# Router gate of the second feed-forward layer: evacuating the projected gate columns on ScalarE instead of VectorE, with the related semaphore counts

A Trainium2 kernel in raw Bass, reviewed for correctness before it was run.

## The reference

~~~python
import numpy as np
import jax
import jax.numpy as jnp
def _softmax(x, axis=-1):
    return jax.nn.softmax(x, axis=axis)
def _gelu(x):
    return jax.nn.gelu(x, approximate=True)
def _silu(x):
    return jax.nn.silu(x)
def _sigmoid(x):
    return jax.nn.sigmoid(x)
def _layernorm(x, axis=-1, eps=1e-05):
    m = jnp.mean(x, axis=axis, keepdims=True)
    v = jnp.var(x, axis=axis, keepdims=True)
    return (x - m) / jnp.sqrt(v + eps)
def _scatter_add(tgt, idx, src, axis=0):
    return tgt.at[idx].add(src)
def _segment_sum(src, seg, n):
    return jax.ops.segment_sum(src, seg, n)
kernel_name = 'mk_macaron_d1_jaxref_r8_f735e7'
def setup_inputs(seed: int=0):
    np.random.seed(seed)
    _w = jnp.asarray
    def _L0_attn_setup():
        import jax, jax.numpy as jnp
        import numpy as np
        D_MODEL = 128
        N_HEADS = 16
        D_HEAD = D_MODEL // N_HEADS
        EPS = 1e-06
        B, N = (1, 256)
        def _phi(x):
            return jax.nn.elu(x) + 1.0
        def _split_heads(y, b, n):
            return y.reshape(b, n, N_HEADS, D_HEAD).transpose(0, 2, 1, 3)
        key = jax.random.key(seed)
        ks = jax.random.split(key, 10)
        s = 1.0 / np.sqrt(D_MODEL)
        return {'x': jax.random.normal(ks[0], (B, N, D_MODEL), dtype=jnp.float32), 'mask': jnp.tril(jnp.ones((N, N), dtype=bool)), 'Wq': jax.random.normal(ks[1], (D_MODEL, D_MODEL), dtype=jnp.float32) * s, 'bq': jax.random.normal(ks[2], (D_MODEL,), dtype=jnp.float32) * s, 'Wk': jax.random.normal(ks[3], (D_MODEL, D_MODEL), dtype=jnp.float32) * s, 'bk': jax.random.normal(ks[4], (D_MODEL,), dtype=jnp.float32) * s, 'Wv': jax.random.normal(ks[5], (D_MODEL, D_MODEL), dtype=jnp.float32) * s, 'bv': jax.random.normal(ks[6], (D_MODEL,), dtype=jnp.float32) * s, 'Wo': jax.random.normal(ks[7], (D_MODEL, D_MODEL), dtype=jnp.float32) * s, 'bo': jax.random.normal(ks[8], (D_MODEL,), dtype=jnp.float32) * s}
    _L0_attn_in = _L0_attn_setup()
    def _L0_ffn_setup():
        import jax, jax.numpy as jnp
        import numpy as np
        NUM_EXPERTS = 8
        TOP_K = 2
        B, S, D, DF = (4, 256, 128, 512)
        key = jax.random.key(seed)
        ks = jax.random.split(key, 5)
        scale_in = 1.0 / np.sqrt(D)
        scale_ff = 1.0 / np.sqrt(DF)
        return {'x': jax.random.normal(ks[0], (B, S, D), dtype=jnp.float32), 'Wg': jax.random.normal(ks[1], (D, NUM_EXPERTS), dtype=jnp.float32) * scale_in, 'W1': jax.random.normal(ks[2], (NUM_EXPERTS, D, DF), dtype=jnp.float32) * scale_in, 'b1': jnp.zeros((NUM_EXPERTS, DF), dtype=jnp.float32), 'W2': jax.random.normal(ks[3], (NUM_EXPERTS, DF, D), dtype=jnp.float32) * scale_ff, 'b2': jnp.zeros((NUM_EXPERTS, D), dtype=jnp.float32)}
    _L0_ffn_in = _L0_ffn_setup()
    _d = {'L0_attn_x': _L0_attn_in['x'], 'L0_attn_mask': _L0_attn_in['mask'], 'L0_attn_Wq': _L0_attn_in['Wq'], 'L0_attn_bq': _L0_attn_in['bq'], 'L0_attn_Wk': _L0_attn_in['Wk'], 'L0_attn_bk': _L0_attn_in['bk'], 'L0_attn_Wv': _L0_attn_in['Wv'], 'L0_attn_bv': _L0_attn_in['bv'], 'L0_attn_Wo': _L0_attn_in['Wo'], 'L0_attn_bo': _L0_attn_in['bo'], 'L0_ffn_Wg': _L0_ffn_in['Wg'], 'L0_ffn_W1': _L0_ffn_in['W1'], 'L0_ffn_b1': _L0_ffn_in['b1'], 'L0_ffn_W2': _L0_ffn_in['W2'], 'L0_ffn_b2': _L0_ffn_in['b2']}
    _x0 = _d['L0_attn_x']
    _d['L0_attn_x'] = jax.random.normal(jax.random.fold_in(jax.random.key(seed), 1), (1, 2048, 128), dtype=_x0.dtype)
    del _x0
    return _d
def reference(L0_attn_x, L0_attn_mask, L0_attn_Wq, L0_attn_bq, L0_attn_Wk, L0_attn_bk, L0_attn_Wv, L0_attn_bv, L0_attn_Wo, L0_attn_bo, L0_ffn_Wg, L0_ffn_W1, L0_ffn_b1, L0_ffn_W2, L0_ffn_b2):
    def _L0_attn_ref(x, mask, Wq, bq, Wk, bk, Wv, bv, Wo, bo):
        import jax, jax.numpy as jnp
        import numpy as np
        D_MODEL = 128
        N_HEADS = 16
        D_HEAD = D_MODEL // N_HEADS
        EPS = 1e-06
        B, N = (1, 256)
        def _phi(x):
            return jax.nn.elu(x) + 1.0
        def _split_heads(y, b, n):
            return y.reshape(b, n, N_HEADS, D_HEAD).transpose(0, 2, 1, 3)
        b, n, _ = x.shape
        q = _phi(_split_heads(x @ Wq.T + bq, b, n))
        k = _phi(_split_heads(x @ Wk.T + bk, b, n))
        v = _split_heads(x @ Wv.T + bv, b, n)
        kv = jnp.einsum('bhnd,bhne->bhnde', k, v)
        kv_prefix = jnp.cumsum(kv, axis=2)
        k_prefix = jnp.cumsum(k, axis=2)
        numer = jnp.einsum('bhnd,bhnde->bhne', q, kv_prefix)
        denom = jnp.einsum('bhnd,bhnd->bhn', q, k_prefix)[..., None]
        out_heads = numer / (denom + EPS)
        merged = out_heads.transpose(0, 2, 1, 3).reshape(b, n, D_MODEL)
        return merged @ Wo.T + bo
    def _L0_ffn_ref(x, Wg, W1, b1, W2, b2):
        import jax, jax.numpy as jnp
        import numpy as np
        NUM_EXPERTS = 8
        TOP_K = 2
        B, S, D, DF = (4, 256, 128, 512)
        gate_logits = jnp.einsum('bsd,de->bse', x, Wg)
        top_w, top_i = jax.lax.top_k(gate_logits, TOP_K)
        top_w = jax.nn.softmax(top_w.astype(jnp.float32), axis=-1).astype(x.dtype)
        onehot = jax.nn.one_hot(top_i, NUM_EXPERTS, dtype=x.dtype)
        w_per_expert = jnp.einsum('bske,bsk->bse', onehot, top_w)
        results = jnp.zeros_like(x)
        for i in range(NUM_EXPERTS):
            h = jax.nn.gelu(jnp.einsum('bsd,df->bsf', x, W1[i]) + b1[i])
            out_i = jnp.einsum('bsf,fd->bsd', h, W2[i]) + b2[i]
            results = results + w_per_expert[..., i:i + 1] * out_i
        return results
    x = L0_attn_x
    x = x + 0.5 * _L0_ffn_ref(_layernorm(x, axis=-1), L0_ffn_Wg, L0_ffn_W1, L0_ffn_b1, L0_ffn_W2, L0_ffn_b2)
    x = x + _L0_attn_ref(_layernorm(x, axis=-1), L0_attn_mask, L0_attn_Wq, L0_attn_bq, L0_attn_Wk, L0_attn_bk, L0_attn_Wv, L0_attn_bv, L0_attn_Wo, L0_attn_bo)
    x = x + 0.5 * _L0_ffn_ref(_layernorm(x, axis=-1), L0_ffn_Wg, L0_ffn_W1, L0_ffn_b1, L0_ffn_W2, L0_ffn_b2)
    return x
_drawn_inputs = setup_inputs
def setup_inputs(seed=0):
    import zlib
    import numpy as np
    out = dict(_drawn_inputs(seed))
    spreads = {'L0_ffn_b1': (0.0, 0.1), 'L0_ffn_b2': (0.0, 0.1)}
    factors = {'L0_attn_bq': 22.089, 'L0_attn_bk': 26.072, 'L0_attn_Wq': 3.116}
    for name, (base, spread) in spreads.items():
        noise = np.random.default_rng([zlib.crc32(name.encode()), seed]).standard_normal(out[name].shape)
        drawn = base * np.exp(spread * noise) if base else spread * noise
        out[name] = jnp.asarray(drawn.astype(out[name].dtype))
    for name, factor in factors.items():
        out[name] = (out[name] * factor).astype(out[name].dtype)
    return out
~~~

## The kernel before

This version passed the check below.

Parts that the change does not touch are left out, as marked.

~~~python
from contextlib import ExitStack
import concourse.bass as bass
from concourse import mybir
F32 = mybir.dt.float32
F32R = mybir.dt.float32r
BF16 = mybir.dt.bfloat16
F16 = mybir.dt.float16
I32 = mybir.dt.int32
U32 = mybir.dt.uint32
ALU = mybir.AluOpType
ACT = mybir.ActivationFunctionType
AX = mybir.AxisListType
P = 128
RING = 3
def at_least(eng, sem, value):
    if isinstance(value, int) and value <= 0:
        return
    eng.wait_ge(sem, value)
def macaron_kernel(nc, x_d, xT_d, Wa, ba, Wg, W1b, W2, b2, out_d):
    D, T = xT_d.shape
    E, DF = W2.shape[0], W2.shape[1]
    H, DH = 16, D // 16
    NT = T // P
    FC = DF // P
    TOPK = 2
    NL = TOPK * T // P
    NS = NL + E - 1
    QD = 3 * D
    VE = DH + 1
    LN_EPS, ATT_EPS = 1e-5, 1e-6
    CH = 4
    WARM_GATE = (4, 5)
    ACT_NORMS = 11
    ACT_STORE = 2
    WARM_COUNTS, WARM_HOTS, WARM_INVERSE, WARM_EXPERTS, WARM_PREFIX = 8, 4, 4, 4, 8
    NC = NT // CH
    KT = TOPK * NT
    HOT_GROUPS = ((("v", 16, 24), ("v", 0, 8), ("v", 8, 16), ("v", 24, 29), ("v", 29, 32)),
                  (("a", 21, 26), ("v", 0, 8), ("v", 8, 15), ("a", 26, 32), ("v", 15, 19), ("v", 19, 21)))
    HOTS = [[(a, b) for who, a, b in g if who == "v"] for g in HOT_GROUPS]
    ACT_HOTS = [[(a, b) for who, a, b in g if who == "a"] for g in HOT_GROUPS]
    WEIGHTS = 6
    PLACES = 2
    TURNS = 2
    BEHIND = 1
    AHEAD = 4
    ACTS = 3
    ITEM_STEPS = 22
    LAG = 22
    LANDED = 4
    EARLY = T // P // 4 - 1
    assert D == P and NS % RING == 0 and WEIGHTS % RING == 0 and WEIGHTS % ACTS == 0 and T & (T - 1) == 0
    with ExitStack() as ctx:
        def sb(name, shape, dt=F32):
            return ctx.enter_context(nc.sbuf_tensor(name, shape, dt))
        def sem(name):
            return ctx.enter_context(nc.semaphore(name))
        banks = ctx.enter_context(nc.psum_tensor("banks", [P, 8, 512], F32))
        ident = sb("ident", [P, P])
        blank = sb("blank", [P, 4 * P], BF16)
        tri = sb("tri", [P, P])
        strict_bf = sb("strict_bf", [P, P], BF16)
        ones_bf = sb("ones_bf", [P, P], BF16)
        per_feature = sb("per_feature", [1, P])
        center = sb("center", [P, P])
        before = sb("before", [P, E, E])
        upto = sb("upto", [P, E, E])
        head_mask = sb("head_mask", [P, VE, H])
        slot_no = sb("slot_no", [P, NS])
        lane_no = sb("lane_no", [P, P], F16)
        token_no = sb("token_no", [P, NT, NL], F16)
        own_lane = sb("own_lane", [P, TOPK])
        w2 = sb("w2", [P, E * DF])
        w1b = sb("w1b", [P, WEIGHTS, DF + FC])
        b2_blk = sb("b2_blk", [P, CH * P])
        wg = sb("wg", [P, E])
        wg_mid = sb("wg_mid", [P, E + 1])
        w_attn = sb("w_attn", [P, QD + P + E])
        turned_w = sb("turned_w", [P, 2, P])
        gate_bo = sb("gate_bo", [P, E])
        x_gate = sb("x_gate", [P, NT, E])
        std_2 = sb("std_2", [P, NT])
        gate = sb("gate", [P, NT, E])
        bias = sb("bias", [1, QD + P])
        w_fold = sb("w_fold", [P, QD + E + P])
        x = sb("x", [P, NT, P])
        rows_sb = sb("rows_sb", [P, 2 * NT * P])
        xn = rows_sb[:, 0:NT * P].rearrange("p (t d) -> p t d", d=P)
        xnT = rows_sb[:, NT * P:]
        xgT = rows_sb
        neg_mean = sb("neg_mean", [P, NT])
        spread = sb("spread", [P, NT])
        stats = sb("stats", [P, NT, 6])
        m_sum = sb("m_sum", [P, NT])
        m_dif = sb("m_dif", [P, NT])
        v_sum = sb("v_sum", [P, NT])
        v_dif = sb("v_dif", [P, NT])
        mean = sb("mean", [P, NT])
        var = sb("var", [P, NT])
        std = sb("std", [P, NT])
        minus_half = sb("minus_half", [P, NT])
        rstd = sb("rstd", [P, NT])
        shift = sb("shift", [P, NT])
        halves_3 = sb("halves_3", [P, CH, 2])
        apart_3 = sb("apart_3", [P, CH])
        apart_quarter_3 = sb("apart_quarter_3", [P, CH])
        var_3 = sb("var_3", [P, CH])
        halves_scale = sb("halves_scale", [P, CH, 2])
        quarter = sb("quarter", [P, CH])
        eps = sb("eps", [P, CH])
        rstd_3 = sb("rstd_3", [P, NT])
        shift_3 = sb("shift_3", [P, NT])
        logit = sb("logit", [P, NT, E])
        beats = sb("beats", [P, NT, E, E - 1])
        rank = sb("rank", [P, NT, E])
# ... lines 116 to 187 left out
        merged = sb("merged", [P, 2, P])
        mT = sb("mT", [P, 2, P])
        xn_rows = [nc.dram_tensor(f"xn_rows{f}", [T, D], F32).ap() for f in range(2)]
        y_rows = [nc.dram_tensor(f"y_rows{f}", [TOPK * T, D], F32).ap() for f in range(2)]
        x_in = [sem(f"x_in{c}") for c in range(NC)]
        wg_in, w2_in, b2_in, attn_in = map(sem, ("wg_in", "w2_in", "b2_in", "attn_in"))
        w1b_in = [sem(f"w1b_in{r}") for r in range(WEIGHTS)]
        experts_ready, expert_w_ready = sem("experts_ready"), sem("expert_w_ready")
        w_all_ready, w_allT_ps, w_allT_sb = map(
            sem, ("w_all_ready", "w_allT_ps", "w_allT_sb"))
        half_ready, diag_ready, mix_ps, x_mid = map(sem, ("half_ready", "diag_ready", "mix_ps", "x_mid"))
        const_step, consts, blank_ready = sem("const_step"), sem("consts"), sem("blank_ready")
        center_ready, fold_ps, fold_sb, bo_added = map(sem, ("center_ready", "fold_ps", "fold_sb", "bo_added"))
        shift_step = sem("shift_step")
        dve_step = sem("dve_step")
        spread_ready, std_ready, shift_ready = sem("spread_ready"), sem("std_ready"), sem("shift_ready")
        xT_in = [sem(f"xT_in{c}") for c in range(NC)]
        mean_ready, rstd_ready, mid_sb = sem("mean_ready"), sem("rstd_ready"), sem("mid_sb")
        xn_pool = sem("xn_pool")
        xn_ready, xn_stored = sem("xn_ready"), sem("xn_stored")
        xnT_ps, xnT_sb, logits_ps = sem("xnT_ps"), sem("xnT_sb"), sem("logits_ps")
        chosen_ready, counts_ps, before_ps = sem("chosen_ready"), sem("counts_ps"), sem("before_ps")
        stats_ready = sem("stats_ready")
        att_var, att_rstd, ln3_root, ln3_step, ln3_ready = map(
            sem, ("att_var", "att_rstd", "ln3_root", "ln3_step", "ln3_ready"))
        hi_ready, ranks_ready, gap_step = map(sem, ("hi_ready", "ranks_ready", "gap_step"))
        inter_ps = sem("inter_ps")
        turned_ps, turned_sb, gate_w_ps, gate_w_sb = map(sem, ("turned_ps", "turned_sb", "gate_w_ps", "gate_w_sb"))
        gate_sb = sem("gate_sb")
        val_ready, hot_ready, back_ps = sem("val_ready"), sem("hot_ready"), sem("back_ps")
        table_ready, pair_ready = sem("table_ready"), sem("pair_ready")
        lo_ready, off_ready, act_hot_ready = sem("lo_ready"), sem("off_ready"), sem("act_hot_ready")
        gap_ready, gap_exp_ready = sem("gap_ready"), sem("gap_exp_ready")
        gathered = [sem(f"gathered{n}") for n in range(NL)]
        scattered = [sem(f"scattered{r}") for r in range(LANDED)]
        last_ready, landed_ready = sem("last_ready"), sem("landed_ready")
        xg_ps, xg_sb, h_ps, h_gelu = map(sem, ("xg_ps", "xg_sb", "h_ps", "h_gelu"))
        y_ps, y_sb = map(sem, ("y_ps", "y_sb"))
        y_loaded = [sem(f"y_loaded{c}") for c in range(NC)]
        xa_sb, xa_ps, xaT_sb, qkv_ps = map(sem, ("xa_sb", "xa_ps", "xaT_sb", "qkv_ps"))
        neg_sb, exp_sb, v_sb, phi_sb = map(sem, ("neg_sb", "exp_sb", "v_sb", "phi_sb"))
        qT_ps, qT_sb, kv_sb, prefix_ps = map(sem, ("qT_ps", "qT_sb", "kv_sb", "prefix_ps"))
        state_ps, state_sb, raw_sb = map(sem, ("state_ps", "state_sb", "raw_sb"))
        prod_sb, local_sb, inter_sb, rden_sb = map(sem, ("prod_sb", "local_sb", "inter_sb", "rden_sb"))
        merged_sb, m_ps, mT_sb, proj_ps, x_attn = map(sem, ("merged_sb", "m_ps", "mT_sb", "proj_ps", "x_attn"))
        x_final, out_stored = sem("x_final"), sem("out_stored")
        item_step, tiles_ready, zeroed = sem("item_step"), sem("tiles_ready"), sem("zeroed")
        def xg_bank(n): return banks[:, n % TURNS, 0:P]
        def turned(i):
            return min(i + 3 + min(max(i, 0) // 3, AHEAD - 2), NL)
        def y_bank(r): return banks[:, 5 + r, 0:P]
        def h_bank(r): return banks[:, 2 + r, :]
        w_allT_bank = banks[:, 7, 0:P]
        def mix_bank(c): return banks[:, (1, 2, 0, 3)[c], :]
        PARTS = (((0, NT // 2), (NT // 2, NT)), ((0, NT - 2), (NT - 2, NT)))
        def logit_bank(k):
            return banks[:, (6, 0)[k], 0:NT * (E + 1)]
# ... lines 245 to 253 left out
        inter_bank = banks[:, 3, 0:H * VE]
        proj_bank, m_bank = banks[:, 6, 0:P + E], banks[:, 6, 2 * P:3 * P]
        state_bank = banks[:, 7, 0:H * VE]
        def uses(r, ring, n):
# ... lines 258 to 314 left out
        def _(pool):
# ... lines 316 to 360 left out
            def logit_gap(f):
                pool.wait_ge(ranks_ready, TOPK * (f + 1))
                both = logit[:, :, :].unsqueeze(1).to_broadcast([P, TOPK, NT, E])
                g.tensor_tensor(won[:, :, :, :], is_rank[:, :, :, :], both, ALU.mult).then_inc(gap_step, 1)
                pool.wait_ge(gap_step, 5 * f + 1)
# ... lines 366 to 416 left out
            def outer(i):
# ... lines 418 to 420 left out
                at_least(pool, prefix_ps, i - 1)
                k4 = qk[:, r, P:2 * P].rearrange("p (h d) -> p h d", h=H).unsqueeze(1).to_broadcast([P, DH, H, DH])
                v4 = vx[:, r, 0:DH, :].unsqueeze(3).to_broadcast([P, DH, H, DH])
                o4 = kv[:, r, :, :].rearrange("p e (h d) -> p e h d", h=H)
                g.tensor_tensor(o4, k4, v4, ALU.mult).then_inc(kv_sb, 1)
# ... lines 426 to 446 left out
            def add_bo(j):
                pool.wait_ge(xa_sb, 2 * j + 2)
                x2 = x[:, 2 * j:2 * j + 2, :]
                g.tensor_tensor(x2, x2, w_fold[:, QD + E:].unsqueeze(1).to_broadcast([P, 2, P]), ALU.add).then_inc(bo_added, 1)
            def own_heads(i):
                pool.wait_ge(raw_sb, i + 1)
# ... lines 453 to 475 left out
        def _(act):
            s = nc.scalar
            def ffn(f):
                if f == 0:
                    act.wait_ge(center_ready, 1)
                    s.activation(warm[:, f, 2:3], eps[:, 0:1], ACT.Sqrt)
                    act.wait_ge(fold_ps, 1)
                    s.copy(wg_mid[:, 0:E], banks[:, 1, 0:E]).then_inc(mid_sb, 1)
                    for t in range(NT):
                        if t % CH == 0:
# ... lines 486 to 510 left out
                if f == 0:
                    act.wait_ge(fold_ps, 2)
                    s.copy(w_fold[:, 0:QD], banks[:, 4, 0:QD]).then_inc(fold_sb, 1)
                    s.copy(w_fold[:, QD:QD + E], wg_mid[:, 0:E]).then_inc(fold_sb, 1)
                    s.copy(w_fold[:, QD + E:], banks[:, 4, QD:]).then_inc(fold_sb, 1)
                s.activation(warm[:, f, 0:1], tri[:, 0:1], ACT.Exp)
                def rows(n):
                    act.wait_ge(xg_ps, NL * f + n + 1)
                    s.copy(xgT[:, n * P:(n + 1) * P], xg_bank(n)).then_inc(xg_sb, 1)
                def gap_weight():
                    act.wait_ge(gap_ready, f + 1)
# ... lines 522 to 525 left out
                if f == 0:
                    act.wait_ge(turned_ps, 2)
                    s.copy(turned_w[:, :, :].rearrange("p a n -> p (a n)"), turned_bank).then_inc(turned_sb, 1)
                    act.wait_ge(gate_w_ps, 2)
                    s.copy(w_attn[:, QD + P:], gate_w_bank[:, 0:E]).then_inc(gate_w_sb, 1)
                    s.copy(gate_bo[:, :], gate_w_bank[:, E:2 * E]).then_inc(gate_w_sb, 1)
                rows(0)
                def step(i):
# ... lines 534 to 545 left out
                act.wait_ge(w_allT_ps, f + 1)
                s.copy(w_allT[:, :], w_allT_bank).then_inc(w_allT_sb, 1)
                step(1)
                step(2)
# ... lines 550 to 562 left out
            def norm(i):
                if i % CH == 0:
                    act.wait_ge(shift_ready, i // CH + 1)
                at_least(act, xa_ps, i - 1)
                s.activation(xa[:, i % 2, :], x[:, i, :], ACT.Identity,
                             bias=shift[:, i:i + 1], scale=rstd[:, i:i + 1]).then_inc(xa_sb, 1)
            def earlier(i):
                act.wait_ge(inter_ps, i + 1)
                at_least(act, local_sb, i)
                s.copy(terms[:, 0:DH, :, DH], inter_bank[:, 0:DH * H].rearrange("p (e h) -> p e h", h=H)).then_inc(inter_sb, 1)
                s.activation(terms[:, DH, :, DH], inter_bank[:, DH * H:], ACT.Identity, bias=att_eps[:, :]).then_inc(inter_sb, 1)
            def pre(i):
                r = i % 2
                act.wait_ge(xa_ps, i + 1)
                at_least(act, qkv_ps, i - 1)
                s.copy(xaT[:, r, :], xa_bank).then_inc(xaT_sb, 1)
                if i >= 2:
                    earlier(i - 2)
                act.wait_ge(qkv_ps, i + 1)
                at_least(act, exp_sb, i - 1)
                s.activation(neg[:, r, :], qkv_bank[:, 0:2 * P], ACT.Relu, scale=-1.0).then_inc(neg_sb, 1)
                at_least(act, kv_sb, i - 1)
                at_least(act, state_ps, i - 1)
                s.copy(vx[:, r, 0:DH, :], qkv_bank[:, 2 * P:QD].rearrange("p (h d) -> p d h", h=H)).then_inc(v_sb, 1)
                s.activation(x_gate[:, i, :], qkv_bank[:, QD:], ACT.Copy, scale=std_2[:, i:i + 1]).then_inc(gate_sb, 1)
                act.wait_ge(neg_sb, i + 1)
                at_least(act, phi_sb, i - 1)
                s.activation(expo[:, r, :], neg[:, r, :], ACT.Exp, scale=-1.0).then_inc(exp_sb, 1)
            def post(i):
                act.wait_ge(m_ps, i + 1)
                at_least(act, proj_ps, i - 1)
                s.copy(mT[:, i % 2, :], m_bank).then_inc(mT_sb, 1)
            act.wait_ge(consts, 16)
            norm(0)
            norm(1)
            pre(0)
            pre(1)
            norm(2)
            NORM_LAG = 2 * CH + 3
            for i in range(NT):
                act.wait_ge(qT_ps, i + 1)
                at_least(act, inter_ps, i - 1)
                s.copy(qT[:, i % 2, :], qT_bank).then_inc(qT_sb, 1)
                if i:
                    post(i - 1)
                if i + 2 < NT:
                    pre(i + 2)
                else:
                    earlier(i)
                if i + 1 < NT:
                    act.wait_ge(state_ps, i + 1)
                    at_least(act, state_sb, i)
                    s.copy(state_raw[:, :], state_bank).then_inc(raw_sb, 1)
                if i + 3 < NT:
                    norm(i + 3)
                if i >= NORM_LAG:
                    norm_3(i - NORM_LAG)
            post(NT - 1)
            for t in range(NT - NORM_LAG, NT):
                norm_3(t)
            ffn(1)
        @block.vector
        def _(dve):
            v = nc.vector
            steps = [0]
            def link(ins):
                steps[0] += 1
                ins.then_inc(dve_step, 1)
                dve.wait_ge(dve_step, steps[0])
            def variance(a, b, done):
                me, mo = stats[:, a:b, 1], stats[:, a:b, 4]
                v.tensor_tensor(m_sum[:, a:b], me, mo, ALU.add).then_inc(dve_step, 1)
                v.tensor_tensor(v_sum[:, a:b], stats[:, a:b, 2], stats[:, a:b, 5], ALU.add).then_inc(dve_step, 1)
                steps[0] += 2
                link(v.tensor_tensor(m_dif[:, a:b], me, mo, ALU.subtract))
                v.tensor_scalar(mean[:, a:b], m_sum[:, a:b], 0.5, None, ALU.mult).then_inc(dve_step, 1)
                steps[0] += 1
                link(v.scalar_tensor_tensor(out=v_dif[:, a:b], in0=m_dif[:, a:b], scalar=0.25, in1=m_dif[:, a:b],
                                            op0=ALU.mult, op1=ALU.mult))
                link(v.scalar_tensor_tensor(out=v_dif[:, a:b], in0=v_sum[:, a:b], scalar=1.0 / D, in1=v_dif[:, a:b],
                                            op0=ALU.mult, op1=ALU.add))
                v.tensor_scalar(var[:, a:b], v_dif[:, a:b], LN_EPS, None, ALU.add).then_inc(done, 1)
            def attention_shift(k):
                a, b = k * CH, (k + 1) * CH
                dve.wait_ge(att_rstd, k + 1)
                v.tensor_tensor(std_2[:, a:b], var[:, a:b], rstd[:, a:b], ALU.mult).then_inc(shift_step, 1)
                v.scalar_tensor_tensor(out=shift[:, a:b], in0=mean[:, a:b], scalar=-1.0, in1=rstd[:, a:b],
                                       op0=ALU.mult, op1=ALU.mult).then_inc(shift_step, 1)
                dve.wait_ge(shift_step, 2 * k + 2)
                v.tensor_scalar(shift[:, a:b], shift[:, a:b], 1.0, None, ALU.add).then_inc(shift_ready, 1)
            def gate_and_route(f):
                for k, (a, b) in enumerate(PARTS[f]):
                    n = b - a
                    if f == 0:
                        dve.wait_ge(logits_ps, k + 1)
                        raw = logit_bank(k).rearrange("p (t e) -> p t e", t=NT)
                        link(v.tensor_copy(logit[:, a:b, :], raw[:, a:b, 0:E]))
                    else:
                        dve.wait_ge(x_attn, 2 * b)
                        dve.wait_ge(gate_w_sb, 2)
                        link(v.tensor_tensor(logit[:, a:b, :], gate[:, a:b, :], gate_bo[:, :].unsqueeze(1).to_broadcast([P, n, E]), ALU.add))
                    if f == 0:
                        v.tensor_scalar(neg_mean[:, a:b], raw[:, a:b, E], -1.0, None, ALU.mult).then_inc(mean_ready, 1)
                    lg, bt = logit[:, a:b, :], beats[:, a:b, :, :]
                    h = E // 2
                    low, high = lg[:, :, 0:h], lg[:, :, h:E]
                    v.tensor_tensor(bt[:, :, h:E, 0:h], low.unsqueeze(2).to_broadcast([P, n, h, h]),
                                    high.unsqueeze(3).to_broadcast([P, n, h, h]), ALU.is_ge).then_inc(dve_step, 1)
                    v.tensor_tensor(bt[:, :, 0:h, 0:h], high.unsqueeze(2).to_broadcast([P, n, h, h]),
                                    low.unsqueeze(3).to_broadcast([P, n, h, h]), ALU.is_gt).then_inc(dve_step, 1)
                    for c in range(0, E, h):
                        low, high = lg[:, :, c:c + 2], lg[:, :, c + 2:c + 4]
                        v.tensor_tensor(bt[:, :, c + 2:c + 4, 4:6], low.unsqueeze(2).to_broadcast([P, n, 2, 2]),
                                        high.unsqueeze(3).to_broadcast([P, n, 2, 2]), ALU.is_ge).then_inc(dve_step, 1)
                        v.tensor_tensor(bt[:, :, c:c + 2, 4:6], high.unsqueeze(2).to_broadcast([P, n, 2, 2]),
                                        low.unsqueeze(3).to_broadcast([P, n, 2, 2]), ALU.is_gt).then_inc(dve_step, 1)
                    low, high = lg[:, :, 0:E:2], lg[:, :, 1:E:2]
                    v.tensor_tensor(bt[:, :, 1:E:2, 6], low, high, ALU.is_ge).then_inc(dve_step, 1)
                    v.tensor_tensor(bt[:, :, 0:E:2, 6], high, low, ALU.is_gt).then_inc(dve_step, 1)
                    steps[0] += 8
                    if f == 1 and k == 0:
                        residual(NT - 1)
                        moments(NT - 1)
                    dve.wait_ge(dve_step, steps[0])
                    link(v.tensor_reduce(rank[:, a:b, :], beats[:, a:b, :, :], AX.X, ALU.add))
                    v.tensor_scalar(chosen[:, a:b, :], rank[:, a:b, :], float(TOPK), None, ALU.is_lt).then_inc(chosen_ready, 1)
                for k in range(TOPK):
                    v.tensor_scalar(is_rank[:, k, :, :], rank[:, :, :], float(k), None, ALU.is_equal).then_inc(ranks_ready, 1)
                dve.wait_ge(ranks_ready, TOPK * (f + 1))
                if f == 0:
                    dve.wait_ge(consts, 16)
                dve.wait_ge(counts_ps, f + 1)
                link(v.tensor_tensor(below[:, :, :], before[:, :, :],
                                     count_bank.unsqueeze(1).to_broadcast([P, E, E]), ALU.mult))
                link(v.tensor_reduce(start[:, :], below[:, :, :], AX.X, ALU.add))
                dve.wait_ge(before_ps, f + 1)
                link(v.tensor_tensor(slot[:, :, :], before_bank.rearrange("p (t e) -> p t e", e=E),
                                     start[:, :].unsqueeze(1).to_broadcast([P, NT, E]), ALU.add))
                link(v.tensor_tensor(picked[:, :, :, :], is_rank[:, :, :, :],
                                     slot[:, :, :].unsqueeze(1).to_broadcast([P, TOPK, NT, E]), ALU.mult))
                with nc.allow_low_precision(reason="whole numbers below 2 ** 24, summed in float32"):
                    link(v.tensor_reduce(pos_i[:, :], picked[:, :, :, :].rearrange("p k t e -> p (k t) e"),
                                         AX.X, ALU.add))
                v.tensor_scalar(hi_i[:, :], pos_i[:, :], 7, None, ALU.logical_shift_right).then_inc(dve_step, 1)
                steps[0] += 1
                link(v.tensor_scalar(lo_i[:, :], pos_i[:, :], P - 1, None, ALU.bitwise_and))
                v.tensor_copy(lo_f[:, :], lo_i[:, :]).then_inc(lo_ready, 1)
                done = [ITEM_STEPS * f]
# ... lines 711 to 719 left out
                for k in range(TOPK):
                    v.tensor_tensor(hi_val[:, half[k], 1, :], slot_no[:, 0:NL].unsqueeze(1).to_broadcast([P, NT, NL]),
                                    hi_i[:, half[k]].unsqueeze(2).to_broadcast([P, NT, NL]),
                                    ALU.is_equal).then_inc(hi_ready, 1)
                item(v.tensor_tensor(end[:, :], start[:, :], count_bank, ALU.add))
                item(v.tensor_scalar(some[:, :], count_bank, 0.0, float(P - 1), ALU.is_gt, ALU.mult))
                item(v.tensor_copy(start_i[:, :], start[:, :]))
                if f == 0:
                    dve.wait_ge(std_ready, 1)
                    link(v.reciprocal(rstd[:, :], std[:, :]))
                    v.tensor_tensor(shift[:, :], neg_mean[:, :], rstd[:, :], ALU.mult).then_inc(rstd_ready, 1)
                dve.wait_ge(hi_ready, 2 * f + 2)
# ... lines 732 to 752 left out
                item(v.tensor_tensor(below_items[:, :, :], upto[:, :, :],
                                     items[:, :].unsqueeze(1).to_broadcast([P, E, E]), ALU.mult))
                item(v.tensor_tensor(shared[:, :], items[:, 0:E - 1], tile_step[:, :], ALU.subtract))
                dve.wait_ge(back_ps, f + 1)
# ... lines 757 to 762 left out
                dve.wait_ge(item_step, done[0])
                item(v.tensor_tensor(past[:, :, :], slot_no[:, :].unsqueeze(2).to_broadcast([P, NS, E]),
                                     end_item[:, :].unsqueeze(1).to_broadcast([P, NS, E]), ALU.is_ge))
                dve.wait_ge(item_step, done[0])
                item(v.tensor_reduce(expert_no[:, :], past[:, :, :], AX.X, ALU.add))
# ... lines 768 to 773 left out
                item(v.tensor_tensor(past_shared[:, :, :], past[:, :, 0:E - 1],
                                     shared[:, :].unsqueeze(1).to_broadcast([P, NS, E - 1]), ALU.mult))
                dve.wait_ge(item_step, done[0])
                item(v.tensor_reduce(item_tile[:, :], past_shared[:, :, :], AX.X, ALU.add))
# ... lines 778 to 782 left out
                dve.wait_ge(gap_exp_ready, f + 1)
                link(v.tensor_scalar(gap_den[:, :], gap_exp[:, :], 1.0, 2.0, ALU.add, ALU.mult))
                link(v.reciprocal(half_w[:, 0, :], gap_den[:, :]))
                v.tensor_tensor(half_w[:, 1, :], half_w[:, 0, :], gap_exp[:, :], ALU.mult).then_inc(half_ready, 1)
                dve.wait_ge(half_ready, f + 1)
                link(v.tensor_tensor(w_pair[:, :, :, :], is_rank[:, :, :, :],
                                     half_w[:, :, :].unsqueeze(3).to_broadcast([P, TOPK, NT, E]), ALU.mult))
                v.tensor_tensor(w_all[:, :, :], w_pair[:, 0, :, :], w_pair[:, 1, :, :], ALU.add).then_inc(w_all_ready, 1)
                item(v.tensor_scalar(item_pos[:, :], item_tile[:, :], float(P), own_lane[:, 0:1], ALU.mult, ALU.add))
                dve.wait_ge(item_step, done[0])
                item(v.tensor_tensor(past_end[:, :, :], item_pos[:, :].unsqueeze(2).to_broadcast([P, NS, E]),
                                     end[:, :].unsqueeze(1).to_broadcast([P, NS, E]), ALU.is_ge))
                dve.wait_ge(item_step, done[0])
                item(v.tensor_reduce(lane_expert[:, :], past_end[:, :, :], AX.X, ALU.add))
# ... lines 797 to 802 left out
                dve.wait_ge(last_ready, 2 * f + 1)
                v.scalar_tensor_tensor(out=landed_sum[:, :, :], in0=last_slot[:, :].unsqueeze(2).to_broadcast([P, EARLY, LANDED]),
                                       scalar=float(T * TOPK * f), in1=residue[:, :, :], op0=ALU.add,
                                       op1=ALU.add).then_inc(last_ready, 1)
# ... lines 807 to 870 left out
            def attend(i):
                r = i % 2
                dve.wait_ge(prefix_ps, i + 1)
                at_least(dve, local_sb, i)
                q4 = qk[:, r, 0:P].rearrange("p (h d) -> p h d", h=H).unsqueeze(1).unsqueeze(1).to_broadcast([P, 3, VE // 3, H, DH])
                v.tensor_tensor(terms[:, :, :, 0:DH].rearrange("p (b e) h d -> p b e h d", b=3),
                                prefix_bank.rearrange("p b (e h d) -> p b e h d", h=H, d=DH), q4, ALU.mult).then_inc(prod_sb, 1)
                dve.wait_ge(prod_sb, i + 1)
                dve.wait_ge(inter_sb, 2 * i + 2)
                at_least(dve, merged_sb, i)
                v.tensor_reduce(local[:, :, :].rearrange("p e h -> p (e h)"),
                                terms[:, :, :, :].rearrange("p e h d -> p (e h) d"), AX.X, ALU.add).then_inc(local_sb, 1)
                if i:
                    residual(i - 1)
                dve.wait_ge(local_sb, i + 1)
                v.reciprocal(rden[:, :], local[:, DH, :]).then_inc(rden_sb, 1)
                if i:
                    moments(i - 1)
                dve.wait_ge(rden_sb, i + 1)
                at_least(dve, m_ps, i - 1)
                v.tensor_tensor(merged[:, r, :].rearrange("p (h d) -> p d h", h=H), local[:, 0:DH, :],
                                rden[:, :].unsqueeze(1).to_broadcast([P, DH, H]), ALU.mult).then_inc(merged_sb, 1)
                if i + 1 < NC:
                    attention_shift(i + 1)
            def residual(i):
                dve.wait_ge(bo_added, i // 2 + 1)
                dve.wait_ge(proj_ps, i + 1)
                v.tensor_tensor(x[:, i, :], proj_bank[:, 0:P], x[:, i, :], ALU.add).then_inc(x_attn, 1)
                dve.wait_ge(gate_sb, i + 1)
                v.tensor_tensor(gate[:, i, :], proj_bank[:, P:], x_gate[:, i, :], ALU.add).then_inc(x_attn, 1)
            def moments(i):
                dve.wait_ge(x_attn, 2 * i + 1)
                v.bn_stats(stats[:, i, :], x[:, i, :]).then_inc(stats_ready, 1)
            for i in range(NT):
                if i + 1 < NT:
                    phi(i + 1)
                attend(i)
            gate_and_route(1)
            experts(1)
            combine(1)
        @block.tensor
        def _(pe):
            mm = nc.tensor.matmul
            def keep_warm(n, bank=6):
                for _ in range(n):
                    mm(banks[:, bank, :], blank[:, 0:P], blank[:, :], start=True, stop=True)
            pe.wait_ge(blank_ready, 1)
            keep_warm(WARM_GATE[0])
            def gate():
                def logits(k):
                    a, b = PARTS[0][k]
                    for t in range(a, b):
                        if t % CH == 0:
                            pe.wait_ge(xT_in[t // CH], 16)
                        last = mm(logit_bank(k)[:, t * (E + 1):(t + 1) * (E + 1)], xnT[:, t * P:(t + 1) * P],
                                  wg_mid[:, :], start=True, stop=True)
                    last.then_inc(logits_ps, 1)
                pe.wait_ge(center_ready, 1)
                pe.wait_ge(wg_in, 16)
                mm(banks[:, 1, 0:E], center[:, :], wg[:, :], start=True, stop=True).then_inc(fold_ps, 1)
# ... lines 931 to 940 left out
            def route(f):
                for k, (a, b) in enumerate(PARTS[f]):
# ... lines 943 to 947 left out
                    for t in range(a, min(b, NT - 1)):
                        left = NT - 1 - t
                        mm(before_bank[:, (t + 1) * E:], ones_bf[:, :],
                           chosen[:, t, :].unsqueeze(1).to_broadcast([P, left, E]), start=(t == 0),
                           stop=False, skip_group_check=True)
                mm(before_bank, strict_bf[:, :], chosen[:, :, :].rearrange("p t e -> p (t e)"),
# ... lines 954 to 985 left out
            def experts(f):
# ... lines 987 to 1051 left out
                    step(i)
                for i in range(NS - BEHIND, NS):
                    output(i)
                if f == 0:
                    pe.wait_ge(b2_in, 16)
                for c in range(NC):
                    mix_bias(c)
                mix_start(0)
                pe.wait_ge(diag_ready, NT * (f + 1))
                for c in range(1, NC):
                    mix_start(c)
                    mix(f, c - 1)
            gate()
            route(0)
            experts(0)
            wqkv = w_fold[:, 0:QD + E]
            def turn_x(i):
                pe.wait_ge(xa_sb, i + 1)
                at_least(pe, xaT_sb, i)
                at_least(pe, qT_sb, i - 1)
                pe.transpose(xa_bank, xa[:, i % 2, :], ident[:, :]).then_inc(xa_ps, 1)
            def project(i):
                at_least(pe, phi_sb, i)
                at_least(pe, exp_sb, i)
                pe.wait_ge(xaT_sb, i + 1)
                mm(qkv_bank, xaT[:, i % 2, :], wqkv, start=True, stop=True).then_inc(qkv_ps, 1)
            def turn_m(i):
                pe.wait_ge(merged_sb, i + 1)
                at_least(pe, x_attn, 2 * i)
                pe.transpose(m_bank, merged[:, i % 2, :], ident[:, :]).then_inc(m_ps, 1)
            def out_proj(i):
                pe.wait_ge(mT_sb, i + 1)
                mm(proj_bank, mT[:, i % 2, :], w_attn[:, QD:], start=True, stop=True).then_inc(proj_ps, 1)
            def attn(i):
                r = i % 2
                lead = i + 2 < NT
                pe.wait_ge(phi_sb, i + 1)
                pe.wait_ge(xaT_sb, min(i + 2, NT))
                pe.transpose(qT_bank, qk[:, r, 0:P], ident[:, :]).then_inc(qT_ps, 1)
                if i == 0:
                    keep_warm(WARM_PREFIX)
                    pe.wait_ge(x_mid, NT)
                pe.wait_ge(kv_sb, i + 1)
                at_least(pe, prod_sb, i)
                n = VE // 3
                for b in range(2):
                    mm(prefix_bank[:, b, :], tri[:, :], kv[:, r, b * n:(b + 1) * n, :].rearrange("p e n -> p (e n)"),
                       start=True, stop=True)
                mm(prefix_bank[:, 2, 0:2 * P], tri[:, :], kv[:, r, 2 * n:, :].rearrange("p e n -> p (e n)"),
                   start=True, stop=True)
                mm(prefix_bank[:, 2, 2 * P:], tri[:, :], qk[:, r, P:2 * P], start=True, stop=True).then_inc(prefix_ps, 1)
                if i:
                    turn_m(i - 1)
                if lead:
                    turn_x(i + 2)
                pe.wait_ge(qT_sb, i + 1)
                if i:
# ... lines 1109 to 1131 left out
_INS = ['x_tiles', 'x_T', 'W_attn', 'b_attn', 'L0_ffn_Wg', 'W1b', 'L0_ffn_W2', 'b2_blk']
def kernel(**inputs):
# ... lines 1134 to 1139 left out
    E, D, DF = W1.shape
    inputs['W1b'] = _np.concatenate([W1, b1.reshape(E, DF // P, P).transpose(0, 2, 1)], axis=2)
    x, b2 = _np.asarray(inputs['L0_attn_x']), _np.asarray(inputs['L0_ffn_b2'])
    NT, CH = x.shape[1] // P, P // (4 * E)
# ... lines 1144 to 1152 left out
    for name in _INS:
        a = _np.ascontiguousarray(inputs[name])
        arrays[f"in_{name}"] = a
        args.append(nc.dram_tensor(f"in_{name}", a.shape, _mybir.dt.from_np(a.dtype), kind="ExternalInput").ap())
    shape = inputs['L0_attn_x'].shape
    out = nc.dram_tensor("out_0", shape, _mybir.dt.float32, kind="ExternalOutput").ap()
# ... lines 1159 to 1162 left out
~~~

## The change

The attention loop's VectorE stream carries one tiny add per token tile, which combines the projected gate columns with `x_gate`. The change takes that add out. ScalarE copies the gate columns of `proj_bank` to `o_gate` after VectorE has finished its residual read. `gate_and_route(1)` then adds `gate_bo` into `x_gate` once for all tiles and adds `o_gate` once per part. `x_attn` now counts one increment per tile, and the new `o_gate_sb` guards reuse of the bank.

~~~diff
--- before.py
+++ after.py
@@ -79,9 +79,9 @@
         turned_w = sb("turned_w", [P, 2, P])
         gate_bo = sb("gate_bo", [P, E])
         x_gate = sb("x_gate", [P, NT, E])
         std_2 = sb("std_2", [P, NT])
-        gate = sb("gate", [P, NT, E])
+        o_gate = sb("o_gate", [P, NT, E])
         bias = sb("bias", [1, QD + P])
         w_fold = sb("w_fold", [P, QD + E + P])
         x = sb("x", [P, NT, P])
         rows_sb = sb("rows_sb", [P, 2 * NT * P])
@@ -212,9 +212,9 @@
             sem, ("att_var", "att_rstd", "ln3_root", "ln3_step", "ln3_ready"))
         hi_ready, ranks_ready, gap_step = map(sem, ("hi_ready", "ranks_ready", "gap_step"))
         inter_ps = sem("inter_ps")
         turned_ps, turned_sb, gate_w_ps, gate_w_sb = map(sem, ("turned_ps", "turned_sb", "gate_w_ps", "gate_w_sb"))
-        gate_sb = sem("gate_sb")
+        gate_sb, o_gate_sb = sem("gate_sb"), sem("o_gate_sb")
         val_ready, hot_ready, back_ps = sem("val_ready"), sem("hot_ready"), sem("back_ps")
         table_ready, pair_ready = sem("table_ready"), sem("pair_ready")
         lo_ready, off_ready, act_hot_ready = sem("lo_ready"), sem("off_ready"), sem("act_hot_ready")
         gap_ready, gap_exp_ready = sem("gap_ready"), sem("gap_exp_ready")
@@ -587,8 +587,11 @@
                 s.activation(x_gate[:, i, :], qkv_bank[:, QD:], ACT.Copy, scale=std_2[:, i:i + 1]).then_inc(gate_sb, 1)
                 act.wait_ge(neg_sb, i + 1)
                 at_least(act, phi_sb, i - 1)
                 s.activation(expo[:, r, :], neg[:, r, :], ACT.Exp, scale=-1.0).then_inc(exp_sb, 1)
+            def gate_part(i):
+                act.wait_ge(x_attn, i + 1)
+                s.copy(o_gate[:, i, :], proj_bank[:, P:]).then_inc(o_gate_sb, 1)
             def post(i):
                 act.wait_ge(m_ps, i + 1)
                 at_least(act, proj_ps, i - 1)
                 s.copy(mT[:, i % 2, :], m_bank).then_inc(mT_sb, 1)
@@ -612,13 +615,16 @@
                 if i + 1 < NT:
                     act.wait_ge(state_ps, i + 1)
                     at_least(act, state_sb, i)
                     s.copy(state_raw[:, :], state_bank).then_inc(raw_sb, 1)
+                if i:
+                    gate_part(i - 1)
                 if i + 3 < NT:
                     norm(i + 3)
                 if i >= NORM_LAG:
                     norm_3(i - NORM_LAG)
             post(NT - 1)
+            gate_part(NT - 1)
             for t in range(NT - NORM_LAG, NT):
                 norm_3(t)
             ffn(1)
         @block.vector
@@ -657,11 +663,14 @@
                         dve.wait_ge(logits_ps, k + 1)
                         raw = logit_bank(k).rearrange("p (t e) -> p t e", t=NT)
                         link(v.tensor_copy(logit[:, a:b, :], raw[:, a:b, 0:E]))
                     else:
-                        dve.wait_ge(x_attn, 2 * b)
-                        dve.wait_ge(gate_w_sb, 2)
-                        link(v.tensor_tensor(logit[:, a:b, :], gate[:, a:b, :], gate_bo[:, :].unsqueeze(1).to_broadcast([P, n, E]), ALU.add))
+                        if k == 0:
+                            dve.wait_ge(gate_sb, NT)
+                            dve.wait_ge(gate_w_sb, 2)
+                            link(v.tensor_tensor(x_gate[:, :, :], x_gate[:, :, :], gate_bo[:, :].unsqueeze(1).to_broadcast([P, NT, E]), ALU.add))
+                        dve.wait_ge(o_gate_sb, b)
+                        link(v.tensor_tensor(logit[:, a:b, :], o_gate[:, a:b, :], x_gate[:, a:b, :], ALU.add))
                     if f == 0:
                         v.tensor_scalar(neg_mean[:, a:b], raw[:, a:b, E], -1.0, None, ALU.mult).then_inc(mean_ready, 1)
                     lg, bt = logit[:, a:b, :], beats[:, a:b, :, :]
                     h = E // 2
@@ -895,12 +904,10 @@
             def residual(i):
                 dve.wait_ge(bo_added, i // 2 + 1)
                 dve.wait_ge(proj_ps, i + 1)
                 v.tensor_tensor(x[:, i, :], proj_bank[:, 0:P], x[:, i, :], ALU.add).then_inc(x_attn, 1)
-                dve.wait_ge(gate_sb, i + 1)
-                v.tensor_tensor(gate[:, i, :], proj_bank[:, P:], x_gate[:, i, :], ALU.add).then_inc(x_attn, 1)
             def moments(i):
-                dve.wait_ge(x_attn, 2 * i + 1)
+                dve.wait_ge(x_attn, i + 1)
                 v.bn_stats(stats[:, i, :], x[:, i, :]).then_inc(stats_ready, 1)
             for i in range(NT):
                 if i + 1 < NT:
                     phi(i + 1)
@@ -1076,9 +1083,10 @@
                 pe.wait_ge(xaT_sb, i + 1)
                 mm(qkv_bank, xaT[:, i % 2, :], wqkv, start=True, stop=True).then_inc(qkv_ps, 1)
             def turn_m(i):
                 pe.wait_ge(merged_sb, i + 1)
-                at_least(pe, x_attn, 2 * i)
+                at_least(pe, x_attn, i)
+                at_least(pe, o_gate_sb, i)
                 pe.transpose(m_bank, merged[:, i % 2, :], ident[:, :]).then_inc(m_ps, 1)
             def out_proj(i):
                 pe.wait_ge(mT_sb, i + 1)
                 mm(proj_bank, mT[:, i % 2, :], w_attn[:, QD:], start=True, stop=True).then_inc(proj_ps, 1)
~~~

## The check

The check is the build for the chip, then a run in the instruction-level simulator with its race detector on. The run must end, and the outputs must be finite and agree with the reference within bounds. The ways it can end:

A. it passes
B. a data race: two accesses to the same memory (SBUF, PSUM or DRAM) that nothing orders, a PSUM bank conflict among them
C. a semaphore race: a wait that different increments can meet, or an increment or clear that is not ordered with a wait and can change what the wait sees
D. deadlock or hang: instructions wait on each other for ever, whether the build finds the cycle, the simulator stops, or the run times out
E. NaN or inf turns up in an output or on the way
F. wrong values: finite, but they differ from the reference by more than the check allows
G. a read of memory that was never written or still holds another tile's data, or an access out of bounds
H. the build refuses the kernel: no space, an operand or instruction that the hardware rules do not allow, or a check of the builder such as low-precision accumulation
I. the chip stops the program with an error

## The review, before the run

Sizes: T = 2048, so NT = 16, and `PARTS[1]` is (0, 14), (14, 16).

**Bank 6 inside the loop.** `proj_bank` and `m_bank` share bank 6, so different columns do not separate engines: the Trainium skill's PSUM page treats bank × quadrant as the unit of collision.
- PE writes the projection, and VectorE reads it after `dve.wait_ge(proj_ps, i + 1)`.
- ScalarE reads the gate columns only after `act.wait_ge(x_attn, i + 1)`, so the two reads never overlap.
- PE next writes the bank in `turn_m(i + 1)`, after `at_least(pe, x_attn, i)` and `at_least(pe, o_gate_sb, i)` evaluated at i + 1. Both readers have finished.
- `post(i + 1)` reads `m_bank` on ScalarE, and `out_proj` follows `mT_sb`. The loop is serial and safe.

**Counts.**
- `x_attn` rises once per `residual`, 16 in all. Visible waits are i + 1 in `moments`, i in `turn_m` and i + 1 in `gate_part`. No visible `2 *` form survives.
- `o_gate_sb` rises 16 times: `gate_part(0..14)` in trips 1..15, then `gate_part(15)`. VectorE waits for 14 and 16.
- `gate_sb` reaches 16 at `pre(15)`, in trip 13. `gate_w_sb` reaches 2 in `ffn(0)`.
- Each of these has one incrementing engine, so no wait can be met by a foreign increment.

**Deadlock.**
- In trip i, `gate_part(i - 1)` needs `residual(i - 1)` inside `attend(i)`. That needs `inter_sb` at 2i + 2, which `earlier(i)` supplies earlier in the same trip.
- It also needs `proj_ps` at i, hence `mT_sb` at i, which `post(i - 1)` supplies near the start of the trip. `bo_added` needs norms from earlier trips.
- `out_proj(i - 1)` must sit in the tail of `attn(i)`. The next `turn_m(i)` waits for `merged_sb` at i + 1, and `attend(i)` reaches that only after this residual.
- `norm(i + 3)` follows `gate_part`, but it feeds `turn_x(i + 3)` in the next PE trip, so no cycle forms.
- At the tail, `turn_m(15)` needs `o_gate_sb` at 15, given in trip 15 before `post(15)`. `residual(15)` runs between the part-0 compares and the part-0 reduce and needs only `post(15)`. `gate_part(15)` follows, and part 1 waits for 16. This closes.

**SBUF.** `x_gate` is updated in place after all 16 ScalarE writes, and `link` orders that before it is read. `o_gate` is written once per tile. The wait for 14 also implies `x_attn` at 14, so dropping `2 * b` loses no order. The shapes [P, 16, 8], [P, 14, 8] and [P, 2, 8] match, and every operand starts at partition 0.

**Numerics.** The association becomes o + (x + bo) instead of (o + x) + bo, a rounding difference in float32. Only an almost exact tie between the second and third expert could flip a route.

**Space.** `o_gate` replaces `gate` at the same size. About 154 semaphores are declared, under the 256 on the core, of which some are reserved.

**Least trusted place.** This is the last ScalarE read of bank 6, `gate_part(NT - 1)`. Before the change, the part-0 `chosen_ready` came after every bank-6 read. Now `residual(15)` precedes that signal, but `o_gate_sb` at 16 is awaited only in part 1.

A PE write to bank 6 in `route(1)` before the part-1 wait would therefore be unordered with ScalarE. `keep_warm` defaults to bank 6, and the banks of `count_bank` and `before_bank` are not shown. Anything after the second `chosen_ready` is ordered through VectorE.

A warm-up issued before the first `chosen_ready` could not have used bank 6 in the passing version, because VectorE was reading logits or the projection there. The `bank` parameter suggests such calls name another bank. The remaining hole is a write to bank 6 between the two parts, which is possible but not the likeliest layout.

A second unseen risk is a hidden wait on the old doubled `x_attn`. The third layer norm appears to go through `stats_ready` and `ln3_ready` instead.

A 0.68, B 0.19, C 0.01, D 0.06, E 0.01, F 0.03, G 0.01, H 0.01, I 0.00

Forecast: A

## The result

The version passed the check.

## An earlier try

An earlier version of this change failed with a data race:

~~~text
PsumBankConflict: PSUM bank conflict (core 0): Activation READ(banks) and the earlier DVE READ(banks) both use PSUM bank 6, partitions 0-31, and nothing orders them: the earlier instruction is DVE instruction #241 and engine Activation is only synchronized with DVE instructions through #238. Two engines may not access one 2048-byte PSUM bank within the same 32-partition quadrant at the same time, reads included and whether or not their bytes overlap (here partitions 0-127 on DVE and 0-127 on Activation): the bank is one single-ported RAM per partition and the hardware does not arbitrate. On trn2 the NEFF runs to completion and NRT reports TRAINIUM_NC_ERROR_TYPE_PSUM_COLLISION (NRT_EXEC_COMPLETED_WITH_ERR, code 1004), a colliding read can return corrupted data and a colliding Activation or DVE write is mostly dropped; measured for every pairing of a PE write, an Activation read or write and a DVE read or write in one block, clean across quadrants and across banks. Order the two with a semaphore wait, or put them on different banks. (neuron-cc's scheduler fences such pairs, in a pass concourse does not run; Tile serializes the accesses to each PSUM bank.)
[cut]
~~~

From that version to this one:

~~~diff
--- before.py
+++ after.py
@@ -583,19 +583,19 @@
                 s.activation(neg[:, r, :], qkv_bank[:, 0:2 * P], ACT.Relu, scale=-1.0).then_inc(neg_sb, 1)
                 at_least(act, kv_sb, i - 1)
                 at_least(act, state_ps, i - 1)
                 s.copy(vx[:, r, 0:DH, :], qkv_bank[:, 2 * P:QD].rearrange("p (h d) -> p d h", h=H)).then_inc(v_sb, 1)
                 s.activation(x_gate[:, i, :], qkv_bank[:, QD:], ACT.Copy, scale=std_2[:, i:i + 1]).then_inc(gate_sb, 1)
                 act.wait_ge(neg_sb, i + 1)
                 at_least(act, phi_sb, i - 1)
                 s.activation(expo[:, r, :], neg[:, r, :], ACT.Exp, scale=-1.0).then_inc(exp_sb, 1)
             def gate_part(i):
-                act.wait_ge(proj_ps, i + 1)
+                act.wait_ge(x_attn, i + 1)
                 s.copy(o_gate[:, i, :], proj_bank[:, P:]).then_inc(o_gate_sb, 1)
             def post(i):
                 act.wait_ge(m_ps, i + 1)
                 at_least(act, proj_ps, i - 1)
                 s.copy(mT[:, i % 2, :], m_bank).then_inc(mT_sb, 1)
             act.wait_ge(consts, 16)
             norm(0)
             norm(1)
             pre(0)
@@ -606,24 +606,24 @@
                 act.wait_ge(qT_ps, i + 1)
                 at_least(act, inter_ps, i - 1)
                 s.copy(qT[:, i % 2, :], qT_bank).then_inc(qT_sb, 1)
                 if i:
                     post(i - 1)
                 if i + 2 < NT:
                     pre(i + 2)
                 else:
                     earlier(i)
-                if i:
-                    gate_part(i - 1)
                 if i + 1 < NT:
                     act.wait_ge(state_ps, i + 1)
                     at_least(act, state_sb, i)
                     s.copy(state_raw[:, :], state_bank).then_inc(raw_sb, 1)
+                if i:
+                    gate_part(i - 1)
                 if i + 3 < NT:
                     norm(i + 3)
                 if i >= NORM_LAG:
                     norm_3(i - NORM_LAG)
             post(NT - 1)
             gate_part(NT - 1)
             for t in range(NT - NORM_LAG, NT):
                 norm_3(t)
             ffn(1)
~~~

## Why

The change puts a second reader, ScalarE, on the projection in PSUM bank 6, where VectorE was its only reader; ScalarE already read `m_bank` there. The columns are disjoint: VectorE reads `proj_bank[:, 0:P]` and ScalarE reads `proj_bank[:, P:]`. That does not help, because both lie in one bank and all quadrants.

**The two reads.** `residual(i)` waits with `dve.wait_ge(proj_ps, i + 1)`. In the earlier try `gate_part(i)` waited on `proj_ps` at i + 1 as well. One matmul released both engines and nothing ordered them against each other. The race detector refused that as a conflict between an Activation read and a DVE read on bank 6.

The present version waits with `act.wait_ge(x_attn, i + 1)`. `x_attn` is incremented only by the `residual` add that reads the bank, and only once per tile. Value i + 1 therefore means that this read has finished.

The same edit also moved `gate_part(i - 1)` below the `state_raw` copy. The wait is the part that orders the reads. The move alone was not run, and neither was the new wait at the old place, so the evidence does not say whether the move was needed or only avoids a stall.

**The next write of the bank.** PE writes `m_bank` in `turn_m(i)`. Before it stand `at_least(pe, x_attn, i)` and `at_least(pe, o_gate_sb, i)`, which cover both reads of tile i - 1. `out_proj(i)` comes after `pe.wait_ge(mT_sb, i + 1)`, so ScalarE has read `m_bank` by then. Without the `o_gate_sb` line, no visible wait would hold `turn_m(i)` behind `gate_part(i - 1)`: `merged_sb` at i + 1 shows VectorE's progress and, through `inter_sb`, that ScalarE has done `earlier(i)`, which comes before `gate_part(i - 1)` in ScalarE's stream. That would be a PE write against a ScalarE read (not run).

**The halved count.** `x_attn` used to rise twice per tile and now rises once, to 16. Of the three old visible waits, those in `moments` and `turn_m` were rescaled, and the `2 * b` wait in `gate_and_route(1)` was replaced by waits on `gate_sb` and `o_gate_sb`.
- If `moments` had kept `2 * i + 1`, `moments(1)` would wait for 3. In VectorE's order it stands in `attend(2)`, after `residual(0)` and `residual(1)`, so the count is 2. The next increment is `residual(2)`, later in the same stream, so VectorE would wait for itself (not run).
- If `turn_m` had kept `2 * i`, `turn_m(1)` would wait for 2. In PE order `out_proj(1)` comes after `turn_m(1)`, and `residual(1)`, which would supply the second increment, waits for `out_proj(1)`. That also hangs (not run).

**The extra wait on ScalarE.** In trip i ScalarE runs `post(i - 1)`, then `earlier(i)` (inside `pre(i + 2)` or directly), then `gate_part(i - 1)`. `residual(i - 1)` needs the projection that `post(i - 1)` feeds, and in `attend(i)` it stands after the wait for `inter_sb` that `earlier(i)` meets. Both suppliers precede the waiter in ScalarE's stream.

**The tail.** `gate_part(14)` runs in trip 15 and `gate_part(15)` after `post(15)`. Part 0 of `gate_and_route(1)` waits for 14 and issues `residual(15)`; part 1 then waits for 16. The in-place add into `x_gate` waits for `gate_sb` at 16 and is closed by `link` before the sums read it.

**Values.** The three terms are summed as o + (x + bo) instead of (o + x) + bo. The outputs stayed within bounds on the inputs of this run.

Some lines of `route`, inside its loop over the two parts and after it, and the banks of `count_bank` and `before_bank` are left out. That no PE write to bank 6 falls between the two parts, unordered with `gate_part(15)`, therefore rests on the pass of the race detector and cannot be read from a printed line.

## On a chip

The Trainium skill's PSUM page says that two engines' reads of one bank and quadrant at the same time collide and can return wrong data, near the edge of the overlap even without an error, so the chip depends on the same `x_attn` and `o_gate_sb` waits that the race detector accepted. Whether the chip's rounding of the gate logits keeps every top-two choice where the second and third expert almost tie is left open; nothing shown measures it.

## The review in hindsight

The forecast was right. The deciding step treats bank and quadrant as the unit of collision, not columns, and then finds that "ScalarE reads the gate columns only after `act.wait_ge(x_attn, i + 1)`, so the two reads never overlap." The earlier try confirms this: with a wait on `proj_ps` in that place the detector refused the kernel.

The other deciding step is the check of the halved `x_attn` against each of its visible waits, which closes the hang that a leftover `2 *` would cause. The worry about bank 6 between the two parts of `gate_and_route(1)` was fair, since `gate_part(NT - 1)` is awaited only in part 1; the run found no conflict there.

One line is loose: `residual(15)` "needs only `post(15)`". It also waits for `bo_added` at 8, which the review covered only for the loop.

## What to carry to other kernels

When part of a PSUM read moves to another engine and both parts lie in one bank and quadrant, the two readers need an order between themselves: a wait on the producer alone releases both at once and allows a bank conflict even on disjoint columns. Let the second reader wait on a semaphore that the first reader's instruction increments, and make the next writer of the bank wait for every reader. When a semaphore's increments per trip change, recompute each wait on it with numbers for the first few trips.
